# A change to a kernel

A Trainium2 kernel in raw Bass. Each change is traced through the code before it is run; then its result is given, and at the end why.

## The inputs

From the reference program:

~~~python
kernel_name = 'mk_macaron_d1_jaxref_r4_257eb4'
_drawn_inputs = setup_inputs
def setup_inputs(seed: int=0):
    np.random.seed(seed)
    _w = jnp.asarray
    def _L0_attn_setup():
        import jax, jax.numpy as jnp
        import numpy as np
        MASK_VAL = -1000000000.0
        D_MODEL = 256
        N_HEADS = 16
        key = jax.random.key(seed)
        ks = jax.random.split(key, 7)
        b, n, d = (2, 512, D_MODEL)
        def xavier(k, shape):
            fan_in, fan_out = (shape[1], shape[0])
            lim = float(np.sqrt(6.0 / (fan_in + fan_out)))
            return jax.random.uniform(k, shape, jnp.float32, -lim, lim)
        return {'x': jax.random.normal(ks[0], (b, n, d), jnp.float32), 'Wq': xavier(ks[1], (d, d)), 'bq': jnp.zeros((d,), jnp.float32), 'Wkv': xavier(ks[2], (2 * d, d)), 'bkv': jnp.zeros((2 * d,), jnp.float32), 'Wo': xavier(ks[3], (d, d)), 'bo': jnp.zeros((d,), jnp.float32)}
    _L0_attn_in = _L0_attn_setup()
    def _L0_ffn_setup():
        import jax, jax.numpy as jnp
        import numpy as np
        CAPACITY_FACTOR = 1.25
        key = jax.random.key(seed)
        ks = jax.random.split(key, 6)
        B, S, H, E = (4, 1024, 256, 8)
        scale = 1.0 / np.sqrt(H)
        return {'tokens': jax.random.normal(ks[0], (B, S, H), dtype=jnp.float32), 'gate_w': jax.random.normal(ks[1], (E, H), dtype=jnp.float32) * scale, 'w1': jax.random.normal(ks[2], (E, H, H), dtype=jnp.float32) * scale, 'b1': jax.random.normal(ks[3], (E, H), dtype=jnp.float32) * 0.01, 'w2': jax.random.normal(ks[4], (E, H, H), dtype=jnp.float32) * scale, 'b2': jax.random.normal(ks[5], (E, H), dtype=jnp.float32) * 0.01}
    _L0_ffn_in = _L0_ffn_setup()
    _d = {'L0_attn_x': _L0_attn_in['x'], 'L0_attn_Wq': _L0_attn_in['Wq'], 'L0_attn_bq': _L0_attn_in['bq'], 'L0_attn_Wkv': _L0_attn_in['Wkv'], 'L0_attn_bkv': _L0_attn_in['bkv'], 'L0_attn_Wo': _L0_attn_in['Wo'], 'L0_attn_bo': _L0_attn_in['bo'], 'L0_ffn_gate_w': _L0_ffn_in['gate_w'], 'L0_ffn_w1': _L0_ffn_in['w1'], 'L0_ffn_b1': _L0_ffn_in['b1'], 'L0_ffn_w2': _L0_ffn_in['w2'], 'L0_ffn_b2': _L0_ffn_in['b2']}
    _x0 = _d['L0_attn_x']
    _d['L0_attn_x'] = jax.random.normal(jax.random.fold_in(jax.random.key(seed), 1), (8, 1024, 256), dtype=_x0.dtype)
    del _x0
    return _d
def setup_inputs(seed=0):
    import zlib
    import numpy as np
    out = dict(_drawn_inputs(seed))
    spreads = {'L0_attn_bq': (0.0, 0.8), 'L0_attn_bkv': (0.0, 0.1), 'L0_attn_bo': (0.0, 0.1)}
    factors = {}
    for name, (base, spread) in spreads.items():
        noise = np.random.default_rng([zlib.crc32(name.encode()), seed]).standard_normal(out[name].shape)
        drawn = base * np.exp(spread * noise) if base else spread * noise
        out[name] = jnp.asarray(drawn.astype(out[name].dtype))
    for name, factor in factors.items():
        out[name] = (out[name] * factor).astype(out[name].dtype)
    return out
~~~

## The kernel

This version passes the check below. Parts that the changes do not touch are left out, as marked.

~~~python
import concourse.bass as bass
from concourse import mybir
from collections import namedtuple
from contextlib import ExitStack
FP32 = mybir.dt.float32
BF16 = mybir.dt.bfloat16
INT32 = mybir.dt.int32
ALU = mybir.AluOpType
ACT = mybir.ActivationFunctionType
AX = mybir.AxisListType
B, S, D = 8, 1024, 256
H, HD = 16, 16
HG, NG = 4, 4
P = 128
TB = S // P
NT = B * TB
DC = D // P
CW = 512
CT = CW // P
NCH = B * S // CW
TOP2_EARLY = (B - 1) * TB - CT
LOADS = 4
E = 8
CAP = int(1.25 * B * S / E)
EPS = 1e-5
KROWS = 6 * HD
MPARTS = 3
MROWS = MPARTS * HG
VW = HD + 1
BIG = 3.0e38
NU = 48
TOP2_OPS = 12
NGRP = NU // HG
RUNS = ((0, 3, 0), (3, 2, 1), (5, 1, 2))
STACK_DMAS = len(RUNS) + sum(times for _, times, _ in RUNS)
PLACE = {
    "v": (5, 9, 18, 21), "otr3": (1, 12), "qk3": (15, 24), "x_norm": (8, 24), "xt": (27, 30, 38, 44),
    "bo": (8, 20, 28, 36), "ont": (1, 10, 20, 30), "wo": (7, 16, 25, 36), "otr0": (13, 33), "qk0": (4, 23),
# ... lines 39 to 48 stand in the diff
MFIN_PARTS = (4, 5)
OEV_AT = 0
EARLY = 15
def group_shape(g):
    if g < CT:
        return 0, g, g * P, True
    jb = g - CT
    return 1, jb, max(0, jb - CT) * P, jb >= CT
def score_banks():
    place, n = {}, 0
    for g in range(NGRP):
        width = CW - group_shape(g)[2]
        share = CW // width
        for h in range(HG):
            place[g, h] = (n + h // share, h % share, share, width)
        n += HG // share
    return place, n
SCORE_BANKS, NSB = score_banks()
def exps_through(g):
    return SCORE_BANKS[g, HG - 1][0] + 1
def exps_before(i):
    return i - 2 if i >= 3 else max(j for j in range(NSB) if j % 3 == i) + 1 - NSB
def max_units():
    full = [(ib, h, 0, CW, False) for ib in range(CT, TB) for h in range(HG)]
    diag = [(ib, h, ib // CT * CW, (ib % CT + 1) * P, True) for ib in range(TB) for h in range(HG)]
    out = diag[:len(full)]
    for f, d in zip(full, diag[len(full):]):
# ... lines 76 to 78 left out
HALF_UNITS = (CT * HG, NU)
def step_plan(hg, prev, nxt, spec):
    extra = {}
    def put(u, *events):
        extra.setdefault(u, []).extend(events)
# ... lines 84 to 88 left out
    def project():
        hq = (hg + NG - 1) % NG
        for c, u in enumerate(PLACE[f"qk{hq}"]):
            put(u, ("use", "qk", hq, c))
            put(u + Q2_LAG, ("q2", hq, c))
            put(u + Q3_LAG, ("q3", hq, c))
    def heads_out():
        hq = (hg + NG - 1) % NG
        for c, u in enumerate(PLACE[f"otr{hq}"]):
            put(u, ("use", "otr", hq, c))
    def gate_jobs(c):
        norm, *units = PLACE[f"gate{c}"]
        norm_jobs("last", c, norm)
        for u, job in zip(units, (("xg", c, 0), ("xg", c, 1), ("lg", c), ("lt", c, "last"))):
            put(u, ("use",) + job)
    if hg > 0 or prev:
        heads_out()
    if prev if hg == 0 else nxt:
        project()
    if hg == 0:
        if prev:
            for j, u in enumerate(PLACE["v"]):
                put(u, ("use", "v", j))
        if nxt:
            for c, u in enumerate(PLACE["x_norm"]):
                norm_jobs("next", c, u)
            for i, u in enumerate(PLACE["xt"]):
                put(u, ("use", "xt", i // 2, i % 2))
    if hg == 1:
        for i, u in enumerate(PLACE["bo"]):
            put(u, ("bo", i))
        if prev:
            for j in range(4):
                put(PLACE["ont"][j], ("use", "ont", j))
                put(PLACE["wo"][j], ("use", "wo", j, "last"))
            put(PLACE["wo"][-1] + 2, ("out",))
    if hg >= 2 and prev:
        gate_jobs(hg - 2)
    if hg >= 2 and nxt and spec:
        for u, what in zip(PLACE["before"][hg - 2], ("lg0", "lt0")):
            put(u, ("use", what, hg - 2))
    if hg == 1 and spec:
        put(PLACE["xload"], ("xload",))
    if not nxt and spec:
        if hg == 1:
            for k in range(TOP2_OPS):
                put(PLACE["top0"][0] + PLACE["top0"][1] * k, ("top0", k))
        if hg == 2:
            put(PLACE["count0"], ("count0",))
            put(PLACE["total0"], ("use", "total0"))
    if hg == NG - 1 and not nxt:
        for u, job in zip(PLACE["end"], (("otr", 3, 0), ("ont", 0), ("wo", 0, "this"), ("ont", 1),
                                                 ("wo", 1, "this"))):
            put(u, ("use",) + job)
        put(PLACE["end"][-1] + 2, ("outs", 0))
        norm_jobs("this", 0, NU - 1 - NORM_LAG - NORM_STEP * (CT - 1))
        put(PLACE["top2"], ("top2",))
    if hg < NG - 1 or nxt:
        for c in range(2):
            for k in range(MFIN_PARTS[c]):
                put(HALF_UNITS[c] - EARLY + k, ("mfin", c, k))
            put(PLACE["mtr"][hg][c], ("use", "mtr", c))
    plan = []
    for g in range(NGRP):
        for h in range(HG):
            plan.append(("st", g, h))
            if h == 0 and not (hg == 0 and not prev and g < 2):
                plan.append(("pv", (g - 2) % NGRP))
            if h == OEV_AT and g in (1, CT + 1) and not (hg == 0 and not prev and g == 1):
                plan.append(("oev", int(g == 1)))
            u = HG * g + h + EARLY
            ahead = 1 + u // NU
            if hg + ahead < NG or nxt:
                plan.append(("s", ahead, u % NU))
            plan += extra.get(HG * g + h, [])
    return [(hg,) + e for e in plan]
def batch_plan(prev, nxt, spec):
    return [e for hg in range(NG) for e in step_plan(hg, prev, nxt, spec)]
def prologue_plan(spec):
    def project(hq, c):
        return [(3, "use", "qk", hq, c), (3, "q2", hq, c), (3, "q3", hq, c)]
    def norm(c):
        return ([(3, "lnstat", "next", c, t) for t in range(CT)] + [(3, "lnaggr", "next", c)]
                + [(3, "lnnorm", "next", c, t) for t in range(CT)])
# ... lines 173 to 183 stand in the diff
                plan += [(3, "mfin", c, k) for k in range(MFIN_PARTS[c])]
# ... lines 185 to 193 stand in the diff
        return (0, "use") + a
    def side(*a):
        return (0, "side") + a
    def pair(j):
        tiles = (2 * j, 2 * j + 1)
        return ([(0, "lnstat", "pair", 1, t) for t in tiles] + [(0, "lnaggr", "pair", j)]
                + [(0, "lnnorm", "pair", 1, t) for t in tiles])
    plan = [(0, "pv", NGRP - 2), (0, "pv", NGRP - 1), (0, "oev", 1), use("otr", 3, 1), side(0, "xg", 0), use("ont", 2),
            side(1, "xg", 1), use("wo", 2, "last"), (0, "outs", 1), side(2, "lg"), use("ont", 3), side(3, "lt"),
            use("wo", 3, "last"), (0, "outs", 2)]
    return (plan + pair(0) + [use("xg", 1, 0)] + pair(1) + [(0, "top2b",)]
# ... lines 205 to 211 stand in the diff
    return sum(e[1] == kind for e in plan)
def make_sections(spec):
    before = {"use": 0, "lnaggr": 0, "lnnorm": 0}
    out = []
    for plan, times, b in ((prologue_plan(spec), 1, -1), (batch_plan(False, True, spec), 1, 0),
                           (batch_plan(True, True, spec), B - 2, 1), (batch_plan(True, False, spec), 1, B - 1),
                           (epilogue_plan(), 1, B)):
        out.append((plan, times, b, dict(before)))
        for k in before:
            before[k] += times * count(plan, k)
    return out, before
PLANS = [make_sections(spec) for spec in (False, True)]
def walk(sig, handle):
    for plan, times, b0, start in PLANS[sig.spec][0]:
        for i in range(times):
            seen = {k: start[k] + i * count(plan, k) for k in start}
            for hg, kind, *a in plan:
                def n(k, more=0):
                    return seen[k] + more
# ... lines 231 to 233 left out
def wait(eng, sem, value):
    if not isinstance(value, int) or value > 0:
        eng.wait_ge(sem, value)
def program(nc, x, wqk_t, wv_t, wo_t, bqk, bv, bo, gate_t, w1_t, b1, w2_t, b2, out):
    with ExitStack() as ctx:
# ... lines 239 to 241 left out
        def pb(name):
            return ctx.enter_context(nc.psum_tensor(name, [P, CW], FP32))
        def sem(name):
            return ctx.enter_context(nc.semaphore(name))
        x_all = sb("x_all", [P, NT, D])
        w_qk = sb("w_qk", [P, DC, NG, P])
        w_v = sb("w_v", [P, DC, D])
        w_o = sb("w_o", [P, DC, D])
        w_gate = sb("w_gate", [P, DC, 32])
        qk_bias = sb("qk_bias", [P, NG])
        qk_scale = sb("qk_scale", [P, 1])
        v_bias = sb("v_bias", [P, DC])
        bo_row = sb("bo_row", [P, 1, D])
        ident = sb("ident", [P, P])
        ident16 = sb("ident16", [P, P], BF16)
        causal = sb("causal", [P, CW], BF16)
# ... lines 258 to 261 left out
        xn = sb("xn", [P, CT, D])
        x_t = sb("x_t", [P, DC, S])
        xg_t = sb("xg_t", [P, DC, CW])
        qk32 = sb("qk32", [P, CW])
        parts = sb("parts", [P, 2, 3, CW], BF16)
        q_stack = sb("q_stack", [P, NG, HG, S], BF16)
        k_stack = sb("k_stack", [P, NG, HG, S], BF16)
        v_aug = sb("v_aug", [P, TB, H, VW])
        probs = sb("probs", [P, 2, HG, CW])
        o_raw = sb("o_raw", [P, S])
        sum_inv = sb("sum_inv", [P, CT * HG, 1])
        o_tok = sb("o_tok", [P, TB, D])
        o_t = sb("o_t", [P, DC, 2 * P])
        max_diag = sb("max_diag", [P, 2, HG, TB])
        max_full = sb("max_full", [P, 2, HG, CT])
        max_rest = sb("max_rest", [P, HG, CT])
        max_parts = sb("max_parts", [P, MPARTS, HG, TB], BF16)
        row_of_head = sb("row_of_head", [32, HG, 1], BF16)
        lg_t = sb("lg_t", [P, P])
        logits = [sb(f"logits{layer}", [P, NT, E]) for layer in range(2)]
# ... lines 282 to 290 left out
        tables = (gate_tables([probs[:, 0, i, :] for i in range(3)], probs[:, 0, 3, :]),
                  gate_tables([x_t[:, 0, 0:CW], x_t[:, 0, CW:S], x_t[:, 1, 0:CW]], x_t[:, 1, CW:S]))
        moe_space = q_stack[:, :, :, :].rearrange("p g h s -> p (g h s)").bitcast(FP32)
        w1_e = moe_space[:, 0:512].rearrange("p (c f) -> p c f", c=DC)
        w2_e = moe_space[:, 512:1024].rearrange("p (c f) -> p c f", c=DC)
        b2_e = moe_space[:, 1024:1280].rearrange("p (t f) -> p t f", t=1)
        b1_e = moe_space[:, 1280:1282]
        hidden = moe_space[:, 2048:3072].rearrange("p (c t) -> p c t", c=DC)
        hidden_e = moe_space[:, 3072:4096].rearrange("p (c t) -> p c t", c=DC)
        y_e = moe_space[:, 4096:5120].rearrange("p (t f) -> p t f", t=CT)
        st_bank = [pb(f"st{i}") for i in range(3)]
        s_bank = [pb(f"s{i}") for i in range(3)]
# ... lines 303 to 308 stand in the diff
        gate_weight_in = sem("gate_weight_in")
        bias_scaled = sem("bias_scaled")
        consts_ready = sem("consts_ready")
        consts_step = sem("consts_step")
        x_in = [sem(f"x_in{i}") for i in range(LOADS)]
        max_rows_ready = sem("max_rows_ready")
        first, again = (Walk(spec, [sem(f"parts_out{i}_{run}") for i in range(2)],
                             [sem(f"stack_in{i}_{run}") for i in range(NG)],
                             *(sem(f"{name}_{run}") for name in WALK_SEMS))
                        for run, spec in (("first", True), ("again", False)))
# ... lines 319 to 330 left out
        STACK_IN = 16 * STACK_DMAS
# ... lines 332 to 337 left out
        def x_tiles(t0, n):
            return x_all[:, bass.ds(t0, n), :]
        def row_out(t, width):
            return misc[:, t * width:(t + 1) * width]
        def vector_stats(t, tile):
            nc.vector.bn_stats(stats[:, t, :], x_tiles(tile, 1)[:, 0, :])
        def vector_aggregate(eng, tiles=range(CT)):
# ... lines 345 to 348 left out
        def vector_normalise(t, tile, dst=xn):
            return nc.vector.tensor_scalar(dst[:, t, :], x_tiles(tile, 1)[:, 0, :], mean_var[:, t, 0:1],
                                           rstd[:, t:t + 1], ALU.subtract, ALU.mult)
        def pool_rstd(eng, fenced, value, t0=0, t1=CT):
            nc.gpsimd.tensor_scalar_add(rstd[:, t0:t1], mean_var[:, t0:t1, 1], EPS).then_inc(fenced, 1)
            eng.wait_ge(fenced, value)
            return nc.gpsimd.tensor_tensor(rstd[:, t0:t1], rstd[:, t0:t1], neg_half[:, t0:t1], ALU.pow)
        moe_rstd_sum = [sem(f"moe_rstd_sum{i}") for i in range(2)]
        def tensor_gate_logits(bank, xt):
            for dc in range(DC):
                for t in range(CT):
                    last = nc.tensor.matmul(bank[32 * t:32 * t + 32, 0:P], w_gate[:, dc, :],
                                            xt[:, dc, t * P:(t + 1) * P], start=dc == 0, stop=dc == DC - 1)
            return last
        def tensor_transpose_tiles(dst, src, t0):
            for dc in range(DC):
                for t in range(2):
                    i = 2 * dc + t
                    last = nc.tensor.transpose(dst[:, i * P:(i + 1) * P],
                                               src[:, t0 + t, dc * P:(dc + 1) * P], ident[:, :])
            return last
        def pair_view(bank):
            return bank[:, :].rearrange("p (c t) -> p c t", c=DC)
        def logits_view(bank):
            return bank[:, 0:P].rearrange("p (t e) -> p t e", t=CT)[:, :, 0:E]
# ... lines 374 to 393 left out
        def run(eng, attention, moe, idle, ready):
            attention(first)
# ... lines 396 to 403 left out
        def _(eng):
            def load_x(chunk, landed):
                eng.dma_start(x_tiles(chunk * CT, CT), x[chunk * CT:(chunk + 1) * CT, :, :].rearrange("t p d -> p t d"))\
                   .then_inc(landed, 16)
            for k in range(LOADS):
                load_x(k, x_in[k])
            def moe_sync(layer):
                def expert(c, e):
                    eng.wait_ge(baton[layer], moe_value(c, e, 0))
                    passed(eng, "sync")
                    for dst, src in ((w1_e, w1_t[bass.ds(e, 1), :, :].rearrange("e (c p) f -> p (e c) f", p=P)),
                                     (w2_e, w2_t[bass.ds(e, 1), :, :].rearrange("e (c p) f -> p (e c) f", p=P)),
                                     (b1_e, b1[bass.ds(e, 1), :].rearrange("e (c p) -> p (e c)", p=P)),
                                     (b2_e, b2[bass.ds(e, 1), :].partition_broadcast(P))):
                        eng.dma_start(dst, src).then_inc(moe_weights_in[layer], 16)
                moe_experts(eng, layer, None, None, expert)
            def handle(sig, b, n, hg, kind, *a):
                if kind == "q3":
                    hq, c = a
                    m = (4, hq if hg == 0 else hq + NG)
                    eng.wait_ge(sig.part3_ready, lin(b, 2 * m[0], 2 * m[1] + c + 1))
                    if c == 0:
                        wait(eng, sig.stack_in[hq], lin(b, STACK_IN, 0 if hg == 0 else STACK_IN))
# ... lines 427 to 433 stand in the diff
                        for r, times, part in RUNS:
                            rows = slice(r * HD, (r + times) * HD)
                            eng.dma_start(q_stack[rows, hq, :, :].rearrange("r h c -> r (h c)"),
                                          part_dram[hq, 0, 0:times, :, :].rearrange("k (d h) c -> (k d) (h c)", h=HG))\
                               .then_inc(sig.stack_in[hq], 16)
                            for copy in range(times):
                                rows = slice((r + copy) * HD, (r + copy + 1) * HD)
                                eng.dma_start(k_stack[rows, hq, :, :].rearrange("r h c -> r (h c)"),
                                              part_dram[hq, 1, part, :, :].rearrange("(d h) c -> d (h c)", h=HG))\
                                   .then_inc(sig.stack_in[hq], 16)
# ... lines 444 to 448 left out
                elif kind == "outs":
                    t0, tiles = ((0, CT), (CT, 2), (CT + 2, 2))[a[0]]
                    eng.wait_ge(sig.misc_free, n("use", 1))
                    eng.dma_start(out[(B - 1) * TB + t0:(B - 1) * TB + t0 + tiles, :, :].rearrange("t p d -> p t d"),
                                  x_tiles((B - 1) * TB + t0, tiles)).then_inc(sig.out_written, 16)
                elif kind == "out":
                    eng.wait_ge(sig.misc_free, n("use", 1))
                    eng.dma_start(out[bass.ds(b * TB - TB, TB), :, :].rearrange("t p d -> p t d"),
                                  x_tiles(b * TB - TB, TB)).then_inc(sig.out_written, 16)
            def attention(sig):
                walk(sig, handle)
                eng.wait_ge(sig.out_written, 16 * (B + 2))
# ... lines 461 to 472 left out
        def _(eng):
            nc.gpsimd.memset(ident[:, :], 0.0)
# ... lines 475 to 480 left out
            nc.gpsimd.affine_select(out=ident[:, :], in_=ident[:, :], compare_op=ALU.not_equal, fill=1.0,
                                    base=0, pattern=[[-1, P]], channel_multiplier=1)
            nc.gpsimd.affine_select(out=causal[:, CW - P:CW], in_=causal[:, CW - P:CW], compare_op=ALU.is_ge,
                                    fill=-BIG, base=0, pattern=[[-1, P]], channel_multiplier=1)
            nc.gpsimd.memset(qk_scale[0:HG * HD, :], HD ** -0.5)
            for e in range(E):
                nc.gpsimd.memset(rank[:, 0, e:e + 1], float(E - e))
            nc.gpsimd.memset(v_aug[:, :, :, HD:VW], 1.0).then_inc(consts_step, 1)
            eng.wait_ge(consts_step, 2)
            for k in range(MPARTS):
                nc.gpsimd.affine_select(out=row_of_head[:, :, :], in_=row_of_head[:, :, :],
                                        compare_op=ALU.not_equal, fill=-1.0, base=-HG * k,
                                        pattern=[[-1, HG], [0, 1]], channel_multiplier=1).then_inc(max_rows_ready, 1)
                eng.wait_ge(max_rows_ready, k + 1)
            nc.gpsimd.tensor_copy(ident16[:, :], ident[:, :]).then_inc(consts_ready, 1)
# ... lines 496 to 501 left out
            def handle(sig, b, n, hg, kind, *a):
                if kind == "st":
                    g, h = a
                    if h == HG - 1 and group_shape(g)[3]:
                        eng.wait_ge(sig.exp_done, lin(b, NSB * NG, NSB * hg + exps_through(g)))
                        now = probs[:, g % 2, :, 0:P]
                        nc.gpsimd.affine_select(out=now, in_=now, compare_op=ALU.is_ge, fill=0.0, base=0,
                                                pattern=[[0, HG], [1, P]], channel_multiplier=-1)\
                            .then_inc(sig.sel_done, 1)
                elif kind == "lnaggr":
                    eng.wait_ge(sig.stats_ready, n("lnaggr", 1))
                    part = (2 * a[1], 2 * a[1] + 2) if a[0] == "pair" else (0, CT)
                    pool_rstd(eng, sig.rstd_sum, n("lnaggr", 1), *part).then_inc(sig.rstd_ready, 1)
                elif kind == "use" and a[0] == "qk":
                    hq, c = a[1:]
                    m = hq if hg == 0 else hq + NG
                    wait(eng, sig.part3_ready, lin(b, 2 * NG, 2 * m + c))
                    eng.wait_ge(sig.misc_free, n("use", 2))
                    nc.gpsimd.tensor_tensor(qk32[:, :], qk32[:, :], parts[:, c, 0, :], ALU.subtract)\
                        .then_inc(sig.rest_ready, 1)
                elif kind == "q3":
                    hq, c = a
                    m = hq if hg == 0 else hq + NG
# ... lines 525 to 527 left out
                elif kind == "bo":
                    eng.wait_ge(sig.xn_ready, n("lnnorm"))
                    now = x_tiles(b * TB + 2 * a[0], 2)
                    nc.gpsimd.tensor_tensor(now, now, bo_row[:, :, :].to_broadcast([P, 2, D]), ALU.add)\
                        .then_inc(sig.bo_added, 1)
            def attention(sig):
                nc.gpsimd.sem_inc(sig.misc_free, 1)
# ... lines 535 to 540 left out
        def _(eng):
            for dst, src in ((w_qk[:, :, :, :], wqk_t.rearrange("(c p) g f -> p c g f", p=P)),
                             (qk_bias[:, :], bqk.rearrange("g p -> p g")),
# ... lines 544 to 547 left out
                eng.dma_start(dst, src).then_inc(weights_in, 16)
            eng.dma_start(w_gate[:, :, 0:E], gate_t.rearrange("(c p) e -> p c e", p=P)).then_inc(gate_weight_in, 16)
            def moe_scalar(layer):
# ... lines 551 to 554 left out
                def chunk(c, turn):
                    eng.wait_ge(baton[layer], turn(4))
                    for dc in range(DC):
                        last = nc.scalar.activation(xg_t[:, dc, :], st_bank[dc][:, :], ACT.Copy)
                    last.then_inc(baton[layer], 1)
                def expert(c, e):
                    eng.wait_ge(baton[layer], moe_value(c, e, 1))
                    for fc in range(DC):
                        nc.scalar.activation(hidden[:, fc, :], st_bank[fc][:, :], ACT.Identity,
                                             bias=b1_e[:, fc:fc + 1])
                    eng.drain()
                    nc.scalar.activation(hidden_e, hidden, ACT.Exp, scale=-1.0).then_inc(baton[layer], 1)
                moe_experts(eng, layer, gate, chunk, expert)
            def evict(sig, b, n, hg, what, *a):
# ... lines 569 to 578 stand in the diff
                    m = hq if hg == 0 else hq + NG
# ... lines 580 to 614 stand in the diff
                if kind == "st":
                    g, h = a
                    i, part, share, width = SCORE_BANKS[g, h]
                    if h == 0:
                        wait(eng, sig.pv_done, lin(b, NGRP * NG, NGRP * hg + g - 1))
                    if part == share - 1:
                        eng.wait_ge(sig.st_full, lin(b, NSB * NG, NSB * hg + i + 1))
                        nc.scalar.activation(probs[:, g % 2, h - part:h + 1, 0:width],
                                             st_bank[i % 3][:, 0:share * width]
                                             .rearrange("p (h c) -> p h c", c=width), ACT.Exp)\
                            .then_inc(sig.exp_done, 1)
                elif kind == "oev":
                    c = a[0]
                    eng.wait_ge(sig.pv_done, lin(b, NGRP * NG, NGRP * hg + (CT, 0)[c]))
                    nc.scalar.activation(o_raw[:, c * CW:(c + 1) * CW], o_bank[:, :], ACT.Copy).then_inc(sig.o_out, 1)
                elif kind == "use":
                    evict(sig, b, n, hg, *a)
                elif kind == "side":
                    k, what, *j = a
                    eng.wait_ge(sig.side_full, k + 1)
                    if what == "xg":
                        taken = nc.scalar.activation(xg_t[:, :, 2 * j[0] * P:2 * (j[0] + 1) * P], pair_view(side_bank),
                                                     ACT.Copy)
                    elif what == "lg":
                        taken = nc.scalar.activation(lg_t[:, :], side_bank[:, 0:P], ACT.Copy)
                    else:
                        taken = nc.scalar.activation(logits[1][:, (B - 1) * TB:(B - 1) * TB + CT, :], logits_view(side_bank),
                                                     ACT.Copy)
                    taken.then_inc(sig.side_free, 1)
# ... lines 644 to 650 left out
        def _(eng):
            for bank in st_bank + s_bank + [o_bank, misc]:
                nc.vector.memset(bank[:, :], 0.0)
            eng.drain().then_inc(consts_ready, 1)
            def top2_op(given, table, t0, t1, k):
                vec = nc.vector
                chosen, work, left, top, best = (part[:, t0:t1, :] for part in table)
                wide = lambda ap: ap.to_broadcast([P, t1 - t0, E])
                given = given[:, t0:t1, :]
# ... lines 660 to 675 left out
            def top2(layer, t0, t1):
# ... lines 677 to 682 left out
            def decide(layer, taken):
                vec = nc.vector
                vec.tensor_scalar(kept[:, 0, :], misc[:, 0:E], float(CAP), None, ALU.is_le).then_inc(taken, 1)
# ... lines 686 to 740 left out
            def handle(sig, b, n, hg, kind, *a):
                if kind == "s":
                    ahead, u = a
                    ib, h, j0, width, diag = MAX_UNITS[u]
                    eng.wait_ge(sig.s_full, lin(b, NU * NG, NU * (hg + ahead) + u + 1))
                    bank = s_bank[u % 3][:, 0:width]
                    if diag:
                        nc.vector.tensor_tensor_reduce(out=bank, in0=bank, in1=causal[:, CW - width:CW],
                                                       scale=1.0, scalar=-BIG, op0=ALU.add, op1=ALU.max,
                                                       accum_out=max_diag[:, (hg + ahead) % 2, h, ib:ib + 1]).then_inc(sig.max_done, 1)
                    else:
                        nc.vector.tensor_reduce(max_full[:, (hg + ahead) % 2, h, ib - CT:ib - CT + 1], bank, AX.X, ALU.max)\
                            .then_inc(sig.max_done, 1)
                elif kind == "mfin":
                    c, k = a
                    step, tiles = (hg + 1) % 2, slice(a[0] * CT, (a[0] + 1) * CT)
                    mx, part = max_diag[:, step, :, tiles], [max_parts[:, i, :, tiles] for i in range(MPARTS)]
# ... lines 758 to 766 left out
                    else:
                        nc.vector.tensor_tensor(part[2], max_rest[:, :, :], part[1], ALU.subtract)\
                            .then_inc(sig.mparts_ready, 1)
                elif kind in ("lnstat", "lnnorm"):
# ... lines 771 to 779 left out
                    else:
                        if t == 0 and what == "pair":
                            eng.wait_ge(sig.rstd_ready, n("lnaggr"))
                            eng.wait_ge(sig.side_full, 2)
# ... lines 784 to 791 left out
                elif kind == "top2b":
                    eng.wait_ge(sig.side_free, 4)
# ... lines 794 to 804 left out
                elif kind == "ones":
                    if sig.spec:
                        hq = a[0]
                        eng.wait_ge(max_rows_ready, MPARTS)
                        rows = nc.vector.tensor_copy(k_stack[KROWS:P, hq, :, :],
                                                     row_of_head[:, :, :].to_broadcast([32, HG, S]))
                        if hq == NG - 1:
                            rows.then_inc(max_rows_ready, 1)
# ... lines 813 to 821 left out
                elif kind == "top2":
                    eng.wait_ge(sig.misc_free, n("use", 1))
                    top2(1, 0, TOP2_EARLY)
                elif kind == "q2":
                    hq, c = a
# ... lines 827 to 829 left out
                elif kind == "use" and a[0] == "otr":
                    hq, c = a[1:]
                    eng.wait_ge(sig.misc_full, n("use", 1))
                    heads = misc[:, :].rearrange("p (q w) -> p q w", w=32)
                    nc.vector.reciprocal(sum_inv[:, :, :], heads[:, :, HD:VW])
                    eng.drain()
                    nc.vector.tensor_tensor(
                        o_tok[:, c * CT:(c + 1) * CT, hq * HG * HD:(hq + 1) * HG * HD]
                        .rearrange("p t (h d) -> p t h d", h=HG),
                        heads[:, :, 0:HD].rearrange("p (t h) d -> p t h d", t=CT),
                        sum_inv[:, :, :].to_broadcast([P, CT * HG, HD])
                        .rearrange("p (t h) d -> p t h d", t=CT), ALU.mult).then_inc(sig.misc_free, 1)
                elif kind == "use" and a[0] == "wo":
                    j, what = a[1:]
                    eng.wait_ge(sig.misc_full, n("use", 1))
                    eng.wait_ge(sig.bo_added, lin(b, 4, j + 1 + BATCH[what] * 4))
                    now = x_tiles(b * TB + (2 * j + BATCH[what] * TB), 2)
                    nc.vector.tensor_tensor(now, misc[:, :].rearrange("p (t d) -> p t d", t=2), now, ALU.add)\
                        .then_inc(sig.misc_free, 1)
# ... lines 849 to 855 left out
            def attention(sig):
                walk(sig, handle)
                eng.wait_ge(sig.misc_free, PLANS[sig.spec][1]["use"] + 1)
# ... lines 859 to 869 left out
        def _(eng):
            eng.wait_ge(consts_ready, CONSTS)
            def moe_tensor(layer):
                def chunk(c, turn):
                    eng.wait_ge(baton[layer], turn(3))
                    for t in range(CT):
                        for dc in range(DC):
                            last = nc.tensor.transpose(st_bank[dc][:, t * P:(t + 1) * P],
                                                       xn[:, t, dc * P:(dc + 1) * P], ident[:, :])
                    last.then_inc(baton[layer], 1)
                def expert(c, e):
                    eng.wait_ge(baton[layer], moe_value(c, e, 0))
                    eng.wait_ge(moe_weights_in[layer], c * (64 * E) + e * 64 + 64)
                    for fc in range(DC):
                        for dc in range(DC):
                            last = nc.tensor.matmul(st_bank[fc][:, :], w1_e[:, dc, fc * P:(fc + 1) * P],
                                                    xg_t[:, dc, :], start=dc == 0, stop=dc == DC - 1)
                    last.then_inc(baton[layer], 1)
                    eng.wait_ge(baton[layer], moe_value(c, e, 3))
                    for t in range(CT):
                        for fc in range(DC):
                            last = nc.tensor.matmul(s_bank[t // 2][:, t % 2 * D:(t % 2 + 1) * D],
                                                    hidden[:, fc, t * P:(t + 1) * P], w2_e[:, fc, :],
                                                    start=fc == 0, stop=fc == DC - 1)
                    last.then_inc(baton[layer], 1)
                moe_experts(eng, layer, None, chunk, expert)
# ... lines 896 to 947 stand in the diff
            def handle(sig, b, n, hg, kind, *a):
                if kind == "st":
                    g, h = a
                    qc, jb, off, _ = group_shape(g)
                    u = HG * g + h
# ... lines 953 to 958 stand in the diff
                        wait(eng, sig.exp_done, lin(b, NSB * NG, NSB * hg + exps_before(i)))
                    score = nc.tensor.matmul(st_bank[i % 3][:, part * width:(part + 1) * width],
                                     k_stack[0:KROWS + MROWS, hg, h, jb * P:(jb + 1) * P],
                                     q_stack[0:KROWS + MROWS, hg, h, qc * CW + off:(qc + 1) * CW],
                                     start=True, stop=True)
                    if part == share - 1:
                        score.then_inc(sig.st_full, 1)
                elif kind == "s":
# ... lines 967 to 973 stand in the diff
                                     k_stack[0:KROWS, hm, h, j0:j0 + width], start=True, stop=True)\
                        .then_inc(sig.s_full, 1)
                elif kind == "pv":
                    g = a[0]
                    back = g >= NGRP - 2
                    of = hg - back
                    _, jb, off, diag = group_shape(g)
                    if g == 0:
                        wait(eng, sig.o_out, lin(b, 2 * NG, 2 * hg))
                    if g == CT:
                        eng.wait_ge(sig.o_out, lin(b, 2 * NG, 2 * hg + 1))
                    if hg == 0 and not back and jb % 2 == 0 and diag:
                        eng.wait_ge(sig.misc_free, v_taken[jb // 2])
# ... lines 987 to 990 left out
                    for h in range(HG):
                        last = nc.tensor.matmul(o_bank[32 * h:32 * h + VW, off:CW],
                                                v_aug[:, jb, of % NG * HG + h, :],
                                                probs[:, g % 2, h, 0:CW - off], start=g in (0, CT),
# ... lines 995 to 998 left out
                elif kind == "side":
                    k, what, *j = a
                    wait(eng, sig.side_free, k)
                    if what == "xg":
                        if k == 0:
                            eng.wait_ge(sig.xn_ready, n("lnnorm"))
                        last = tensor_transpose_tiles(side_bank, xn, 2 * j[0])
                    elif what == "lg":
                        last = tensor_gate_logits(side_bank, xg_t)
                    else:
                        last = nc.tensor.transpose(side_bank[:, 0:P], lg_t[:, :], ident[:, :])
                    last.then_inc(sig.side_full, 1)
# ... lines 1011 to 1017 left out
_OUT_SHAPE = (NT, P, D)
def kernel(L0_attn_x, L0_attn_Wq, L0_attn_bq, L0_attn_Wkv, L0_attn_bkv, L0_attn_Wo, L0_attn_bo,
# ... lines 1020 to 1023 left out
    def grouped(q, k):
        parts = [p.reshape(p.shape[:-1] + (NG, HG, HD)).swapaxes(-1, -2).reshape(p.shape[:-1] + (NG, HG * HD))
# ... lines 1026 to 1028 left out
    wk, wv = a["L0_attn_Wkv"][:D], a["L0_attn_Wkv"][D:]
    arrays = {
# ... lines 1031 to 1034 left out
        "bqk": grouped(a["L0_attn_bq"], a["L0_attn_bkv"][:D]),
# ... lines 1036 to 1052 left out
~~~

## The check

Each version is built for the chip and then run in the instruction-level simulator with its race detector on. The run must end, and the outputs must be finite and agree with the reference within bounds. A version can fail by a data race, a semaphore race, a deadlock, NaN or inf, wrong values, a read of memory that it has not written, or a refusal by the build. The simulator fills memory that was never written with NaN and refuses most reads of bytes that still belong to an earlier tile.

## Change 1, to the kernel above

~~~diff
--- before.py
+++ after.py
@@ -39,10 +39,9 @@
     "otr1": (0, 9), "qk1": (5, 26), "gate0": (4, 19, 23, 31, 36),
     "otr2": (1, 9), "qk2": (5, 22), "gate1": (4, 18, 26, 31, 37),
     "end": (24, 26, 29, 32, 35), "top2": 17, "before": ((12, 17), (12, 28)), "xload": 0, "top0": (2, 4), "count0": 2,
-    "total0": 7,
+    "total0": 7, "pro_v": (1, 3), "pro_qk": (8, 17, 26, 35, 44, 53), "pro_before": (5, 12),
     "mtr": ((33, 40), (39, 42), (14, 40), (14, 42)),
 }
-PROLOGUE_FIRST, PROLOGUE_STEP = 2, 9
 NORM_STEP = 1
 NORM_LAG = 9
 Q2_LAG, Q3_LAG = 3, 5
@@ -173,11 +172,15 @@
     def turn(c):
         return [(3, "use", "xt", c, j) for j in range(2)]
     plan = norm(0) + turn(0) + norm(1) + [(3, "weights",)] + project(0, 0) + turn(1) + project(0, 1)
-    plan += [(3, "use", "v", j) for j in range(2)] + project(1, 0) + [(3, "use", "v", j) for j in range(2, 4)]
-    plan += project(1, 1) + [(3, "ones", hq) for hq in range(NG)]
+    plan += [(3, "ones", hq) for hq in range(NG)] + [(3, "use", "v", j) for j in range(2)]
+    jobs = {u: [(3, "use", "v", j)] for j, u in zip((2, 3), PLACE["pro_v"])}
+    for i, u in enumerate(PLACE["pro_qk"]):
+        for job, at in zip(project(1 + i // 2, i % 2), (u, u + 7, u + 9)):
+            jobs.setdefault(at, []).append(job)
     if spec:
-        plan += [(3, "use", what, c) for c in range(2) for what in ("lg0", "lt0")]
-    halves = [(hq, c) for hq in range(2, NG) for c in range(2)]
+        for c, u in enumerate(PLACE["pro_before"]):
+            jobs.setdefault(u, []).append((3, "use", "lg0", c))
+            jobs.setdefault(u + 2, []).append((3, "use", "lt0", c))
     for u in range(NU + EARLY):
         for c in range(2):
             if u == HALF_UNITS[c]:
@@ -185,9 +188,7 @@
             if u == HALF_UNITS[c] + 6:
                 plan.append((3, "use", "mtr", c))
         plan.append((3, "s", 1 + u // NU, u % NU))
-        for i, half in enumerate(halves):
-            first = PROLOGUE_FIRST + i * PROLOGUE_STEP
-            plan += [job for job, at in zip(project(*half), (first, first + 7, first + 9)) if at == u]
+        plan += jobs.get(u, [])
     return plan
 def epilogue_plan():
     def use(*a):
@@ -205,7 +206,8 @@
             + [use("xg", 1, 1), use("lg", 1), use("lt", 1, "last")])
 WALK_SEMS = ("misc_full", "misc_free", "stats_ready", "rstd_ready", "rstd_sum", "xn_ready", "rest_ready",
              "part2_ready", "part3_ready", "st_full", "exp_done", "sel_done", "pv_done", "o_out", "s_full",
-             "max_done", "mparts_ready", "bo_added", "out_written", "side_full", "side_free")
+             "max_done", "mparts_ready", "bo_added", "out_written", "side_full", "side_free",
+             "first_half_in")
 Walk = namedtuple("Walk", ("spec", "parts_out", "stack_in") + WALK_SEMS)
 BATCH = {"last": -1, "pair": -1, "this": 0, "next": 1}
 def count(plan, kind):
@@ -303,6 +305,9 @@
         o_bank = pb("o_bank")
         misc = pb("misc")
         side_bank = s_bank[0]
+        prologue_ring = (misc, *st_bank)
+        def use_bank(b, n):
+            return misc if b >= 0 else prologue_ring[n("use") % len(prologue_ring)]
         misc16 = misc[:, :].bitcast(BF16)
         part_dram = nc.dram_tensor("part_dram", [NG, 2, 3, HG * HD, S], BF16, kind="Internal").ap()
         weights_in = sem("weights_in")
@@ -427,7 +432,20 @@
                     for qk in range(2):
                         eng.dma_start(part_dram[hq, qk, :, :, c * CW:(c + 1) * CW].rearrange("k p c -> p k c"),
                                       parts[qk * HG * HD:(qk + 1) * HG * HD, c, :, :]).then_inc(sig.parts_out[c], 16)
-                    if c == 1:
+                    if b < 0 and hq == 0:
+                        eng.wait_ge(sig.parts_out[c], 32)
+                        landed, cols = (sig.first_half_in, sig.stack_in[0])[c], slice(c * CW, (c + 1) * CW)
+                        for r, times, part in RUNS:
+                            rows = slice(r * HD, (r + times) * HD)
+                            eng.dma_start(q_stack[rows, hq, :, cols],
+                                          part_dram[hq, 0, 0:times, :, cols].rearrange("k (d h) c -> (k d) h c", h=HG))\
+                               .then_inc(landed, 16)
+                            for copy in range(times):
+                                rows = slice((r + copy) * HD, (r + copy + 1) * HD)
+                                eng.dma_start(k_stack[rows, hq, :, cols],
+                                              part_dram[hq, 1, part, :, cols].rearrange("(d h) c -> d h c", h=HG))\
+                                   .then_inc(landed, 16)
+                    elif c == 1:
                         for half in range(2):
                             eng.wait_ge(sig.parts_out[half], lin(b, 32 * m[0], 32 * m[1] + 32))
                         wait(eng, sig.pv_done, lin(b, NGRP * m[0], NGRP * (m[1] - 3)))
@@ -569,10 +587,11 @@
                 if what in ("otr", "wo", "total0"):
                     return
                 eng.wait_ge(sig.misc_full, n("use", 1))
+                bank = use_bank(b, n)
                 if what == "v":
                     j = a[0]
                     nc.scalar.activation(v_aug[:, 2 * j:2 * j + 2, :, 0:HD],
-                                         misc[:, :].rearrange("p (t h d) -> p t h d", t=2, d=HD), ACT.Copy)\
+                                         bank[:, :].rearrange("p (t h d) -> p t h d", t=2, d=HD), ACT.Copy)\
                         .then_inc(sig.misc_free, 1)
                 elif what == "qk":
                     hq, c = a
@@ -580,35 +599,35 @@
                     wait(eng, sig.parts_out[c], lin(b, 32 * NG, 32 * m))
                     wait(eng, sig.part3_ready, lin(b, 2 * NG, 2 * m + c))
                     for dst in (qk32[:, :], parts[:, c, 0, :]):
-                        last = nc.scalar.activation(dst, misc[:, :], ACT.Identity, bias=qk_bias[:, hq:hq + 1],
+                        last = nc.scalar.activation(dst, bank[:, :], ACT.Identity, bias=qk_bias[:, hq:hq + 1],
                                                     scale=qk_scale[:, :])
                     last.then_inc(sig.misc_free, 1)
                 elif what == "xt":
                     c, j = a
                     t0 = c * CW + 2 * j * P
-                    nc.scalar.activation(x_t[:, :, t0:t0 + 2 * P], pair_view(misc), ACT.Copy).then_inc(sig.misc_free, 1)
+                    nc.scalar.activation(x_t[:, :, t0:t0 + 2 * P], pair_view(bank), ACT.Copy).then_inc(sig.misc_free, 1)
                 elif what == "xg":
                     j = a[1]
-                    nc.scalar.activation(xg_t[:, :, 2 * j * P:2 * (j + 1) * P], pair_view(misc), ACT.Copy)\
+                    nc.scalar.activation(xg_t[:, :, 2 * j * P:2 * (j + 1) * P], pair_view(bank), ACT.Copy)\
                         .then_inc(sig.misc_free, 1)
                 elif what in ("lg", "lg0"):
-                    nc.scalar.activation(lg_t[:, :], misc[:, 0:P], ACT.Copy).then_inc(sig.misc_free, 1)
+                    nc.scalar.activation(lg_t[:, :], bank[:, 0:P], ACT.Copy).then_inc(sig.misc_free, 1)
                 elif what == "lt":
                     nc.scalar.activation(logits[1][:, bass.ds(b * TB + (a[0] * CT + BATCH[a[1]] * TB), CT), :],
-                                         logits_view(misc), ACT.Copy).then_inc(sig.misc_free, 1)
+                                         logits_view(bank), ACT.Copy).then_inc(sig.misc_free, 1)
                 elif what == "lt0":
-                    nc.scalar.activation(logits[0][:, bass.ds(b * TB + (a[0] * CT + TB), CT), :], logits_view(misc),
+                    nc.scalar.activation(logits[0][:, bass.ds(b * TB + (a[0] * CT + TB), CT), :], logits_view(bank),
                                          ACT.Copy).then_inc(sig.misc_free, 1)
                 elif what == "ont":
                     for dc in range(DC):
-                        last = nc.scalar.activation(o_t[:, dc, :], misc[:, dc * 2 * P:(dc + 1) * 2 * P],
+                        last = nc.scalar.activation(o_t[:, dc, :], bank[:, dc * 2 * P:(dc + 1) * 2 * P],
                                                     ACT.Identity, bias=v_bias[:, dc:dc + 1])
                     last.then_inc(sig.misc_free, 1)
                 elif what == "mtr":
                     c, hm = a[0], (hg + 1) % NG
                     rows = slice(KROWS, KROWS + MROWS)
                     nc.scalar.activation(q_stack[rows, hm, :, c * CW:(c + 1) * CW],
-                                         misc[rows, :].rearrange("p (o c) -> p o c", o=1)
+                                         bank[rows, :].rearrange("p (o c) -> p o c", o=1)
                                          .to_broadcast([MROWS, HG, CW]), ACT.Copy)\
                         .then_inc(sig.misc_free, 1)
             def handle(sig, b, n, hg, kind, *a):
@@ -896,52 +915,60 @@
             def total_counts():
                 return nc.tensor.matmul(misc[:, 0:E], v_aug[:, 0, 0, HD:VW].to_broadcast([P, P]), counts[:, :],
                                         start=True, stop=True)
-            v_taken = {}
+            v_taken, xt_taken = {}, {}
             def fill(sig, b, n, hg, what, *a):
-                wait(eng, sig.misc_free, n("use", 1))
+                bank = use_bank(b, n)
+                if b >= 0 or what == "lt0":
+                    eng.wait_ge(sig.misc_free, n("use", 1))
+                else:
+                    wait(eng, sig.misc_free, n("use", 1) + 1 - len(prologue_ring))
+                    if what in ("qk", "v", "lg0"):
+                        eng.wait_ge(sig.misc_free, xt_taken[a[0] // 2 if what == "v" else a[-1]])
+                    elif what == "xt":
+                        xt_taken[a[0]] = n("use", 2)
                 if what == "v":
                     v_taken[a[0]] = n("use", 2)
                     for t in range(2):
                         for dc in range(DC):
                             t0 = (2 * a[0] + t) * P
-                            last = nc.tensor.matmul(misc[:, t * D:(t + 1) * D], x_t[:, dc, t0:t0 + P],
+                            last = nc.tensor.matmul(bank[:, t * D:(t + 1) * D], x_t[:, dc, t0:t0 + P],
                                                     w_v[:, dc, :], start=dc == 0, stop=dc == DC - 1)
                 elif what == "qk":
                     hq, c = a
                     for dc in range(DC):
-                        last = nc.tensor.matmul(misc[:, :], w_qk[:, dc, hq, :], x_t[:, dc, c * CW:(c + 1) * CW],
+                        last = nc.tensor.matmul(bank[:, :], w_qk[:, dc, hq, :], x_t[:, dc, c * CW:(c + 1) * CW],
                                                 start=dc == 0, stop=dc == DC - 1)
                 elif what in ("xt", "xg"):
                     eng.wait_ge(sig.xn_ready, n("lnnorm"))
-                    last = tensor_transpose_tiles(misc, xn, 2 * a[1])
+                    last = tensor_transpose_tiles(bank, xn, 2 * a[1])
                 elif what == "lg":
-                    last = tensor_gate_logits(misc, xg_t)
+                    last = tensor_gate_logits(bank, xg_t)
                 elif what == "lg0":
-                    last = tensor_gate_logits(misc, x_t[:, :, a[0] * CW:(a[0] + 1) * CW])
+                    last = tensor_gate_logits(bank, x_t[:, :, a[0] * CW:(a[0] + 1) * CW])
                 elif what == "total0":
                     eng.wait_ge(counted, 1)
                     last = total_counts()
                 elif what in ("lt", "lt0"):
-                    last = nc.tensor.transpose(misc[:, 0:P], lg_t[:, :], ident[:, :])
+                    last = nc.tensor.transpose(bank[:, 0:P], lg_t[:, :], ident[:, :])
                 elif what == "otr":
                     hq, c = a
                     own = hq == hg
                     eng.wait_ge(sig.o_out, lin(b, 2 * NG, 2 * (hg + own) + c - 1))
                     for t in range(CT):
                         t0 = c * CW + t * P
-                        last = nc.tensor.transpose(misc[:, t * P:(t + 1) * P], o_raw[:, t0:t0 + P], ident[:, :])
+                        last = nc.tensor.transpose(bank[:, t * P:(t + 1) * P], o_raw[:, t0:t0 + P], ident[:, :])
                 elif what == "ont":
-                    last = tensor_transpose_tiles(misc, o_tok, 2 * a[0])
+                    last = tensor_transpose_tiles(bank, o_tok, 2 * a[0])
                 elif what == "wo":
                     for t in range(2):
                         for dc in range(DC):
-                            last = nc.tensor.matmul(misc[:, t * D:(t + 1) * D], o_t[:, dc, t * P:(t + 1) * P],
+                            last = nc.tensor.matmul(bank[:, t * D:(t + 1) * D], o_t[:, dc, t * P:(t + 1) * P],
                                                     w_o[:, dc, :], start=dc == 0, stop=dc == DC - 1)
                 elif what == "mtr":
                     c = a[0]
                     eng.wait_ge(sig.mparts_ready, lin(b, 2 * NG, 2 * (hg + 1) + c + 1))
                     for t in range(CT):
-                        last = nc.tensor.matmul(misc[KROWS:KROWS + MROWS, t * P:(t + 1) * P],
+                        last = nc.tensor.matmul(bank[KROWS:KROWS + MROWS, t * P:(t + 1) * P],
                                                 max_parts[:, :, :, :].rearrange("p k h t -> p (k h) t")[:, :, c * CT + t],
                                                 ident16[:, :], start=True, stop=True)
                 last.then_inc(sig.misc_full, 1)
@@ -953,6 +980,7 @@
                     if u == 0:
                         if b == 0 and hg == 0:
                             eng.wait_ge(max_rows_ready, MPARTS + 1)
+                            eng.wait_ge(sig.misc_free, n("use", 1))
                         eng.wait_ge(sig.stack_in[hg], lin(b, STACK_IN, STACK_IN))
                     i, part, share, width = SCORE_BANKS[g, h]
                     if part == 0:
@@ -967,7 +995,9 @@
                     ahead, u = a
                     hm = (hg + ahead) % NG
                     ib, h, j0, width, _ = MAX_UNITS[u]
-                    if u == 0:
+                    if u == 0 and b < 0 and ahead == 1:
+                        eng.wait_ge(sig.first_half_in, STACK_IN)
+                    elif u == (HALF_UNITS[0] if b < 0 and ahead == 1 else 0):
                         eng.wait_ge(sig.stack_in[hm], lin(b, STACK_IN, STACK_IN * (1 + (hg + ahead) // NG)))
                     wait(eng, sig.max_done, lin(b, NU * NG, NU * (hg + ahead) + u - 2))
                     nc.tensor.matmul(s_bank[u % 3][:, 0:width], q_stack[0:KROWS, hm, h, ib * P:(ib + 1) * P],
~~~

### Trace

1. Hunks, in order.
 - PLACE gains `pro_v`, `pro_qk`, `pro_before`; PROLOGUE_FIRST and PROLOGUE_STEP go.
 - `prologue_plan`: `ones` moves earlier. v2 and v3, all of qk1 to qk3, and lg0/lt0 go into `jobs`, keyed by unit u of the "s" loop.
 - WALK_SEMS gains `first_half_in`.
 - `prologue_ring` = misc, st0, st1, st2, with `use_bank`.
 - Sync `q3`: for b < 0 and hq 0, each 512-column half of q_stack/k_stack is loaded separately.
 - ACT `evict` and PE `fill` use `bank`; `fill` has looser waits and `xt_taken`.
 - PE `st`: an extra misc_free wait at batch 0. PE `s`: `first_half_in` at u 0 and `stack_in` at u 16.

2. Plan coverage. `pro_qk` has six entries, and `project(1 + i // 2, i % 2)` gives (1,0) to (3,1). The last unit is 53 + 9 = 62, and `range(NU + EARLY)` ends at 62, so no job is dropped. At u 17 the list holds q3(1,0) and then use(1,1), the order of the old list. The v jobs fall at 1 and 3, lg0 at 5 and 12, lt0 at 7 and 14. No job is lost or doubled.

3. Ring arithmetic. Use n takes bank n % 4 and waits misc_free >= n − 2. Pool's initial `sem_inc(sig.misc_free, 1)` makes the value 1 + freed, so freed >= n − 3 and uses 0 to n − 4 are out. Use 4 waits 2, so use 0 is freed and misc is clear. Use 7 waits 5, so use 3 (st2) is freed. The prologue's kinds are xt, qk, v, lg0, lt0 and mtr, all freed by ACT in strict FIFO, so counts name particular uses.

4. Could use 3's wait for 1 be met by ACT's first release rather than Pool's increment? Use 0 is an xt with `eng.wait_ge(sig.xn_ready, n("lnnorm"))`. The normalise needs `rstd` from Pool's `lnaggr`, and Pool executes `sem_inc` first in `attention`. Pool's increment therefore always precedes ACT's first: one value, one meaning.

5. What did the old full wait also order? Previously misc_free >= n + 1 proved x_t, lg_t and the like written. For x_t, `xt_taken[a[0]] = n("use", 2)` holds after j = 1 the value for both evictions of chunk c. With xt uses 0 and 1, chunk 0 has 3, meaning two freed. qk and lg0 index by `a[-1]` = c; v indexes j // 2, and v1 reads tiles 2 and 3, in chunk 0, while v2 reads tiles 4 and 5, in chunk 1. All keys are set earlier: `turn(1)` precedes `project(0, 1)`, v2 and lg0. The second walk overwrites them in the same order.

6. lg_t: lt0 keeps the full wait n + 1, so lg0's eviction has landed. ACT's rewrite of lg_t for c = 1 waits misc_full of that later use; matmuls complete in program order, so lt0 of c = 0 has read it. mtr has its own `mparts_ready` wait and needs nothing from earlier evictions. This point closes by those two lines.

7. st banks against their other users. In the prologue "s" uses only s_bank. Batch 0 opens with `st`, u == 0, whose new wait `n("use", 1)` demands every prologue use freed before st0 is written; later scores follow on PE's queue. All later uses have b >= 0 and take misc. In the second walk, uses 1 and 2 write st0 and st1 without a misc_free wait, but follow use 0 on PE. Use 0's xn_ready comes from Vector after its MoE work, which follows ACT's reads of st_bank along the baton. The MoE lines on Vector are left out; the printed chain hidden → PE → s_bank supports this.

8. PSUM operands. Each st bank is [P, 512] fp32, like misc. Vector's memset covers st, s, o and misc before `consts_ready`, and PE waits CONSTS. Each group starts with start=True; gate logits use separate quadrants 32t. mtr writes rows 96 to 107 and ACT reads just these. ACT reading one bank while PE writes another is the allowed case by the Trainium skill's PSUM page, which forbids only sharing a bank and quadrant.

9. The half loads. RUNS gives 3 + 6 = 9 DMAs, so STACK_IN = 144. With b = −1, c = 0 waits `parts_out[0]` 32, the two 16-count DMAs just issued, with no other DMA on that semaphore in flight; the full count means landed data. It then adds 144 to first_half_in, and c = 1 adds 144 to stack_in[0], exactly what the later `lin(0, 144, 144)` expects. Shapes: q_stack[0:48, 0, :, cols] is [48, 4, 512]; the source `k (d h) c -> (k d) h c` merges, as stride 64·S equals 16 times 4·S. The k copies are [16, 4, 512] on both sides.

10. Do units 0 to 15 read only the first half? `out = diag[:len(full)]` takes 16 units: ib 0 to 3, j0 = 0, widths 128 to 512, query columns below 512. Yes. At u 16, `HALF_UNITS[0]`, PE waits stack_in[0] >= −144 + 288 = 144. At u 48, ahead = 2 and u % 48 = 0: the elif compares with 0 and waits stack_in[1] 144, whose q3(1,1) falls at u 26. Batch 0's first score rests on both waits, on the same engine.

11. Reuse of part_dram. In batch 0, q3 for hq 0 waits stack_in[0] 144, which no longer counts the first half's loads. Is the overwrite of columns 0 to 511 then a race with them? It also waits part3_ready, from Pool, from ACT's qk eviction, from a PE fill issued after the `first_half_in` wait. The path exists, so this is ordered. The same path, or pv_done, covers overwriting the stacks.

12. `ones` moved earlier writes k_stack rows 96 to 127; the DMAs write rows 0 to 95. It waits max_rows_ready MPARTS. Scores still wait MPARTS + 1.

13. Deadlock. PE at s 0 needs q3(0,0) and at s 16 needs q3(0,1), both planned before the loop. ACT's qk eviction waits parts_out and part3_ready of earlier projections, which need no later PE work. mfin and mtr at 16/22 and 48/54 need units already issued. The wait at batch 0 needs only prologue evictions. Vector's q2 at u + 7 needs a fill already issued at u. Nothing is circular.

14. `lnnorm`'s guard on xn is left out; `norm(1)` and `turn(0)` keep their places, so n("use") = 2 there as before. Two more semaphores leave the count below the 256 on the core, of which some are reserved.

15. Weighing: no fault was found. The riskiest new access is PE's read of x_t without the full misc_free wait, closed by `eng.wait_ge(sig.misc_free, xt_taken[...])`; next is the half-stack read, closed by `eng.wait_ge(sig.first_half_in, STACK_IN)`. The forecast is a pass, with some doubt left by omitted lines.

Verdict before the run: it passes the check (chance of passing: 86 in 100).

### Result

The version passed the check. It also gave the right result on a Trainium2 chip.

## Why change 1 passed

A near version deadlocked:

~~~text
DeadlockException: Deadlock detected!
simulate(): machine quiescent with 23 timeline(s) still parked — deadlock:
  core 0 I-11675: parked on SemWait { wait: SyncWait { sync_type: semaphore, id: 122, ant_name: Some("rest_ready_first"), wait_mode: sem_ge_imm, wait_value: Some(9), wait_reg: None }, receive_overhead_ns: 7 }
  core 0 I-122: parked on SemWait { wait: SyncWait { sync_type: semaphore, id: 124, ant_name: Some("part3_ready_first"), wait_mode: sem_ge_imm, wait_value: Some(9), wait_reg: None }, receive_overhead_ns: 0 }
[cut]
~~~

From that version to this one:

~~~diff
--- before.py
+++ after.py
@@ -40,5 +40,5 @@
     "otr2": (1, 9), "qk2": (5, 22), "gate1": (4, 18, 26, 31, 37),
     "end": (24, 26, 29, 32, 35), "top2": 17, "before": ((12, 17), (12, 28)), "xload": 0, "top0": (2, 4), "count0": 2,
-    "total0": 7, "pro_v": (1, 3), "pro_qk": (8, 17, 28, 37, 46, 55), "pro_before": (5, 12),
+    "total0": 7, "pro_v": (1, 3), "pro_qk": (8, 17, 26, 35, 44, 53), "pro_before": (5, 12),
     "mtr": ((33, 40), (39, 42), (14, 40), (14, 42)),
 }
~~~

The easiest break is a job keyed past the end of the unit loop. The prologue now files the projections of qk1 to qk3 in `jobs` at `(u, u + 7, u + 9)`, and only `plan += jobs.get(u, [])` inside `for u in range(NU + EARLY)` emits them. That range has 63 units, the last being 62. With `"pro_qk": (8, 17, 26, 35, 44, 53)` the final q3 lands on 53 + 9 = 62 and is still issued.

The near version ends the tuple with 55. Its q2 falls on 62, but q3(3, 1) falls on 64, and the builder silently drops it on every engine. The prologue then makes seven third parts instead of eight. Batch 0's first projection (hq 0, at hg 1) has m = 4, so Pool's `use qk` waits `part3_ready` >= 8, which never comes, and sync's q3 waits for 9.

The message shows `part3_ready_first` at 9, likely that sync wait. It also shows `rest_ready_first` at 9, likely Vector's q2 behind the Pool subtraction that never ran.

Three other risks close on printed lines: x_t by `xt_taken`, the score banks by batch 0's `eng.wait_ge(sig.misc_free, n("use", 1))`, and the half stacks by `first_half_in`. The deciding rule comes from the code.

The trace in hindsight. The forecast was right. Step 2 decided it: 53 + 9 = 62 is the last index of `range(NU + EARLY)`, the margin that the near version overran. Recounted: the ring wait n − 2, 9 DMAs for 144, the 16 first units, and stack_in reaching 144 all hold. One clause of step 7 is false: in the second walk, of uses 1 and 2, only use 1 writes without a misc_free wait. Use 2 is qk(0, 0), so it waits for `xt_taken[0]`, which is 3. The step's conclusion does not depend on that clause. Step 7's order through the MoE baton and step 14's `lnnorm` guard rested on left-out lines. The result settles the `lnnorm` guard for the simulator run, and the right output on the chip agrees with it.

To carry over. When jobs are filed by unit number and emitted by a bounded loop, check that the largest start plus its largest lag is inside the range, since a dropped producer can appear only later, as a semaphore count that never arrives.
